# A change to a kernel

A Trainium2 kernel in raw Bass. Each change is traced through the code before it is run; then its result is given, and at the end why.

## The inputs

From the reference program:

~~~python
kernel_name = 'mk_flamingo_gated_d2_seqx_r8_d88a8e'
~~~

The reference program's inputs, by name, type and shape:

~~~text
x: float32 [4, 256, 256]
ctx_1024: float32 [4, 256, 128]
mask_BxS2_bf1: bool [4, 256]
g_xattn: float32 [2]
g_ffn: float32 [2]
L0_xattn_in_proj_w: float32 [256, 128]
L0_xattn_conv_w: float32 [256, 1, 4]
L0_xattn_conv_b: float32 [256]
L0_xattn_x_proj_w: float32 [40, 256]
L0_xattn_dt_proj_w: float32 [256, 8]
L0_xattn_dt_proj_b: float32 [256]
L0_xattn_A_log: float32 [256, 16]
L0_xattn_D: float32 [256]
L0_ffn_c_fc: float32 [256, 1024]
L0_ffn_c_proj: float32 [256, 1024]
L1_xattn_Wq: float32 [256, 2048]
L1_xattn_Wk: float32 [128, 1024]
L1_xattn_Wv: float32 [128, 1024]
L1_xattn_Wo: float32 [2048, 256]
L1_ffn_gate_w: float32 [64, 256]
L1_ffn_w_gate: float32 [64, 256, 128]
L1_ffn_w_up: float32 [64, 256, 128]
L1_ffn_w_down: float32 [64, 128, 256]
~~~

## The kernel

This version passes the check below. Parts that the changes do not touch are left out, as marked.

~~~python
from contextlib import ExitStack
import concourse.bass as bass
from concourse import mybir
F32 = mybir.dt.float32
BF16 = mybir.dt.bfloat16
U32 = mybir.dt.uint32
U8 = mybir.dt.uint8
ALU = mybir.AluOpType
ACT = mybir.ActivationFunctionType
AX = mybir.AxisListType
P = 128
NB, L, DM = 4, 256, 256
NT = NB * L // P
T = NB * L
DC = 128
ND = 2
NST, NTAP, RANK = 16, 4, 8
NPROJ = RANK + 2 * NST
HID = 1024
NH, NKV, HD = 16, 8, 128
NE, TOPK, CAP, FE = 64, 8, 128, 128
REC = DM + 2 * TOPK + 1
EPS = 1e-5
ROUND = 12582912.0
SLOTW = 3 * DM
NSLOT = 32
PRE = 10
WCOLS = NSLOT * SLOTW
KVCOL = WCOLS - 2 * NKV * T
def wait(eng, sem, value):
    if isinstance(value, int) and value <= 0:
        return
    eng.wait_ge(sem, value)
def run_steps(eng, count, unroll, stages, cuts=(), first=None):
    depth = max(lag for lag, _ in stages)
    def straight(steps):
        for s in steps:
            for lag, fn in stages:
                t = s - lag
                if 0 <= t < count:
                    fn(t, t % unroll, t // unroll, t)
# ... lines 42 to 57 left out
):
    stack = ExitStack()
    with stack:
        sem = lambda name: stack.enter_context(nc.semaphore(name))
        sbuf = lambda name, shape, dt=F32: stack.enter_context(nc.sbuf_tensor(name, shape, dt))
        NREC = NE * CAP
        xg_dram = nc.dram_tensor("dispatched", [NREC + T * TOPK, REC], F32, kind="Internal").ap()
        yk_dram = nc.dram_tensor("expert_out", [T * TOPK + NREC, DM], F32, kind="Internal").ap()
        ident = sbuf("ident", [P, P])
        identb = sbuf("identb", [P, P], BF16)
        tri = sbuf("tri", [P, P])
        ones = sbuf("ones", [P, P])
# ... lines 70 to 77 left out
        xres = sbuf("xres", [P, NT, DM])
# ... lines 79 to 82 left out
        NTMP = 23000
        NTAIL = 2700
        tmp = sbuf("tmp", [P, NTMP])
        def carver(area, size):
            at = [0]
            def take(cols, dt=F32, parts=P):
                n = cols if dt in (F32, U32) else (cols + 1) // 2 if dt == BF16 else (cols + 3) // 4
                a = at[0]
                at[0] += n
                assert at[0] <= size, (at[0], size)
                v = area[0:parts, a:a + n]
                return v if dt == F32 else v.bitcast(dt)
            return take
# ... lines 96 to 105 left out
        prod = sp_l
        upad = mt(ND * NB * (L + NTAP - 1)).rearrange("p (e b l) -> p e b l", e=ND, b=NB)
        xdbl = mt(T)
        ctxn = v2(mt(NT * DC), NT)
# ... lines 110 to 154 left out
        qT = ft(2 * HID, BF16).rearrange("p (r h t) -> p r h t", r=2, h=HID // P)
        w1q = v2(ft(ND * HID, BF16), ND)
        w2q = v2(rl[:, 0].bitcast(BF16), ND)
        w2T = v2(ft(HID // P * DM, BF16), HID // P)
        stf, mvf, rsf, sml, wsc = ft(16), ft(8), ft(4), ft(32), ft(16)
# ... lines 160 to 173 left out
        mx, nm, sume, rc = v2(ab(4), 2), v2(ab(4), 2), v2(ab(4), 2), v2(ab(4), 2)
        mask_sb = ab(NB * L, U8)
        maskb = v2(ab(NB * L), NB)
        mask_now = ab(L)
        valid = ab(NB)
        rec = v2(ab(2 * REC), 2)
        xTr = v2(ab(DM), ND)
# ... lines 181 to 208 left out
        ps = stack.enter_context(nc.psum_tensor("ps", [P, 8 * 512], F32))
        bank = lambda k, n=1: ps[:, 512 * k:512 * (k + n)]
# ... lines 211 to 226 left out
        scan_done, prod_done, prod_used = sem("scan_done"), sem("prod_done"), sem("prod_used")
        yz_done, yT_ps, x1_done = sem("yz_done"), sem("yT_ps"), sem("x1_done")
        dve_chain, pool_chain = sem("dve_chain"), sem("pool_chain")
        scale_done, wround_done = sem("scale_done"), sem("wround_done")
        wabs_done, wsum_ps, w1_done, w2_done, w2T_ps, w2T_sb = (sem("wabs_done"), sem("wsum_ps"), sem("w1_done"),
                                                                 sem("w2_done"), sem("w2T_ps"), sem("w2T_sb"))
        st_done, rstd_done, xn_done, xT_ps, hi_done, r1_done = (sem("st_done"), sem("rstd_done"), sem("xn_done"),
                                                                sem("xT_ps"), sem("hi_done"), sem("r1_done"))
# ... lines 235 to 266 left out
        NCONST = 18
        NKVG = 2 * NKV * T // 512
        KV_DVE = range(10, 20)
        def wait_kv(eng, g):
            by_dve = sum(i in KV_DVE for i in range(g + 1))
            wait(eng, kv_dve, by_dve)
            wait(eng, kv_act, g + 1 - by_dve)
        def kv_place(g):
            n, h = (g % 16) // 2, g % 2
            at = 2 + g % 2 if g < 20 else 2 - g % 2 if g < 26 else 1
            return (kT if g < 16 else vS)[:, n, 512 * h:512 * h + 512], bank(at)
        NU = 2 * NKV
        run_units = lambda eng, stages: run_steps(eng, NB * NU, NU, stages, first=NU)
        def tile_at(step, h, fn):
            return step - h, lambda t, r, q, low: fn(h, q, 2 * q + h) if r == h else None
        @block.sync
        def _(sp):
# ... lines 284 to 307 left out
            def load_experts(e, slot, signal):
                dst = weights[:, bass.ds(slot * SLOTW, 2 * SLOTW)]
                gu = dst[:, 0:4 * DM].rearrange("p (w g f) -> p w g f", g=2, f=FE)
                for g, w in enumerate((w_gate, w_up)):
                    sp.dma_start(gu[:, :, g, :], w[bass.ds(e, 2)].rearrange("a (c p) f -> p (a c) f", p=P)
                                 ).then_inc(signal, 16)
                sp.dma_start(v2(dst[:, 4 * DM:], 2), w_down[bass.ds(e, 2)].rearrange("a p f -> p a f")
                             ).then_inc(signal, 16)
            wq_cols = Wq.rearrange("(c p) n -> p c n", p=P)
            def load_wq(t, r, q, low):
                if r % 2:
                    return
                j = r // 2
                if low >= 4:
                    sp.wait_ge(q_ps, NKV * q + j - 1)
                sp.dma_start(wq_sb[:, j % 2], wq_cols[:, :, 2 * j * HD:(2 * j + 2) * HD]).then_inc(ld_wq[j % 2], 16)
            sp.wait_ge(x1_done, NB)
            for e in range(0, PRE, 2):
                load_experts(e, e, ld_preA)
# ... lines 327 to 329 left out
            run_units(sp, [(0, load_wq)])
            sp.wait_ge(x3_done, NB * NKV)
            for e in range(PRE, NSLOT, 2):
                load_experts(e, e, ld_preB)
            sp.wait_ge(init_done, 32)
            sp.wait_ge(dispatched, 16 * NT * TOPK)
            def load_xg(t, r, q, low):
                if r % 2:
                    return
                if low >= 8:
                    sp.wait_ge(xgT_ps, t - 6)
                    sp.wait_ge(row_done, t - 6)
                src = xg_dram[bass.ds(t * CAP, 2 * CAP), :].rearrange("(a p) f -> p a f", p=P)
                sp.dma_start(xg[:, r:r + 2, :], src).then_inc(xg_ld[r // 2], 16)
            def load_next(t, r, q, low):
                if low + NSLOT >= NE or r % 2 == 0:
                    return
                sp.wait_ge(yd_ps, t + 1)
                if low >= 8:
                    sp.wait_ge(w_ld[r // 2], 48 * q)
                load_experts(t - 1 + NSLOT, t - 1, w_ld[r // 2])
# ... lines 351 to 366 left out
        def _(pool):
            def unit(out_ap, step):
                return pool.affine_select(out=out_ap, in_=out_ap, compare_op=ALU.not_equal, fill=1.0, base=0,
                                          pattern=[[-1, P]], channel_multiplier=1)
# ... lines 371 to 377 left out
            pool.memset(ident[:, :], 0.0).then_inc(consts, 1)
            pool.memset(identb[:, :], 0.0).then_inc(consts, 1)
            pool.wait_ge(consts, 2)
            unit(ident[:, :], 1).then_inc(consts, 1)
            unit(identb[:, :], 1).then_inc(consts, 1)
            pool.memset(upad[:, :, :, 0:NTAP - 1], 0.0).then_inc(consts, 1)
            pool.memset(nhalf[:, :], -0.5).then_inc(consts, 1)
# ... lines 385 to 398 left out
            for e in range(ND):
                pool.memset(dA[:, e].rearrange("p (b l) -> p b l", b=NB)[:, :, 0:1], 0.0).then_inc(sel_done, 1)
            pool.memset(ones[:, :], 1.0).then_inc(consts, 1)
            pool.memset(tri[:, :], 1.0).then_inc(consts, 1)
# ... lines 403 to 417 left out
            def prods(t, r, q, low):
                for e in range(ND):
                    m = 2 * t + e
                    pool.wait_ge(scan_done, m + 1)
                    if e == 0:
                        pool.wait_ge(c_sb, t + 1)
                    wait(pool, prod_used, m - 1 if low > 0 or e > 0 else 0)
                    pool.tensor_tensor(prod[:, e], hst[:, e], csb[:, r], ALU.mult).then_inc(prod_done, 1)
            run_steps(pool, NST, 2, [(0, prods)])
            def rstd(src, dst, stats, tmp_count, signal, t):
                pool.wait_ge(stats, t + 1)
                pool.tensor_scalar(dst, src, EPS, None, ALU.add).then_inc(pool_chain, 1)
                tmp_count[0] += 1
                pool.wait_ge(pool_chain, tmp_count[0])
                pool.tensor_tensor(dst, dst, nhalf[:, 0:1], ALU.pow).then_inc(signal, 1)
            chain = [6]
            def rstd2(t, *_):
                r = t % 2
                wait(pool, xn_done, t - 1)
                rstd(mvf[:, 2 * r + 1:2 * r + 2], rsf[:, r:r + 1], st_done, chain, rstd_done, t)
            def square(t, *_):
                pool.wait_ge(relu_done, t + 1)
                wait(pool, qf_done, t - 1)
                pool.tensor_tensor(sq[:, t % 2], rl[:, t % 2], rl[:, t % 2], ALU.mult).then_inc(sq_done, 1)
            def rstd3(t, *_):
                r = t % 2
                wait(pool, xn3_done, t - 1)
                rstd(mv3[:, 2 * r + 1:2 * r + 2], rs3[:, r:r + 1], st3_done, chain, rstd3_done, t)
            run_steps(pool, NT, NT, [(6, rstd3), (0, rstd2), (2, square)])
            def vcopy(t, r, q, low):
                if r % 2:
                    return
                j = r // 2
                if low >= 4:
                    pool.wait_ge(pv_ps, t - 2)
                pool.tensor_copy(vbuf[:, j % 2], vS[:, bass.ds(2 * q, 2), j * HD:(j + 1) * HD]).then_inc(vb_done, 1)
            def rstd4(h, q, k):
                pool.wait_ge(st4_done, k + 1)
                pool.sem_inc(scatter_go, 1)
                pool.tensor_scalar(rmv[:, h, 2:3], rmv[:, h, 1:2], EPS, None, ALU.add).then_inc(rstd4_sum, 1)
                pool.wait_ge(rstd4_sum, k + 1)
                pool.tensor_tensor(rmv[:, h, 2:3], rmv[:, h, 2:3], nhalf[:, 0:1], ALU.pow).then_inc(rstd4_done, 1)
            def dispatch(ranks):
                def fn(h, q, k):
                    pool.wait_ge(loc_done, k + 1)
                    pool.sem_inc(scatter_go, 1)
                    for i in ranks:
                        pool.indirect_dma_start(xg_dram, bass.IndirectOffsetOnAxis(loc[:, h, i:i + 1], 0), rec[:, h, :],
                                                None).then_inc(dispatched, 16)
                    if h == 1 and ranks[-1] == TOPK - 1:
                        pool.wait_ge(dispatched, 16 * 2 * TOPK * (q + 1))
                        pool.sem_inc(rec_free, 1)
                return fn
# ... lines 471 to 476 left out
                             *(tile_at(27 + i, 0, dispatch(third[i])) for i in range(3)),
                             *(tile_at(29 + i, 1, dispatch(third[i])) for i in range(3))])
            def scatter(t, r, q, low):
                if low >= 4:
                    pool.wait_ge(scattered[r % 4], 16 * (2 * q + r // 4))
                pool.wait_ge(ysb_done, t + 1)
                pool.sem_inc(scatter_go, 1)
                pool.indirect_dma_start(yk_dram, bass.IndirectOffsetOnAxis(row[:, r], 0), ysb[:, r, :],
                                        None).then_inc(scattered[r % 4], 16)
            run_steps(pool, NE, 8, [(0, scatter)])
        @block.scalar
        def _(act):
            act.wait_ge(ld_gates, 32)
            act.activation(tg[:, :], gates[:, :], ACT.Tanh).then_inc(tanh_done, 1)
            act.wait_ge(ld_small, 16 * 3)
            act.wait_ge(ld_vec, 16 * 5)
            act.activation(aexp, alog, ACT.Exp).then_inc(a_exp, 1)
            for n in range(2):
                act.wait_ge(ctxT_ps, n + 1)
                act.activation(ctxT[:, 512 * n:512 * n + 512], bank(n), ACT.Copy).then_inc(ctxT_sb, 1)
            act.wait_ge(consts, 5)
            for g in range(4):
                e, h = g // 2, g % 2
                act.wait_ge(xin_ps, g + 1)
                act.activation(upad[:, e, 2 * h:2 * h + 2, NTAP - 1:], v2(bank(4 + g), 2), ACT.Copy).then_inc(upad_sb, 1)
            def kv_evac(*groups):
                for g in groups:
                    act.wait_ge(kv_ps, g + 1)
                    dst, src = kv_place(g)
                    act.activation(dst, src, ACT.Copy).then_inc(kv_act, 1)
            def gate(*tiles):
                for t in tiles:
                    act.activation(zs[:, t], xres[:, t, :], ACT.Silu, bias=nb1[:, t:t + 1],
                                   scale=rs1[:, t:t + 1]).then_inc(zs_done, 1)
            act.preload_act_table(ACT.Silu)
            kv_evac(0, 1, 2, 3)
            act.wait_ge(conv_done, 1)
            act.activation(u[:, 0], conv_acc[:, 0], ACT.Silu).then_inc(u_sb, 1)
            kv_evac(4, 5, 6, 7)
            act.wait_ge(conv_done, 2)
            act.activation(u[:, 1], conv_acc[:, 1], ACT.Silu).then_inc(u_sb, 1)
            kv_evac(8, 9)
            act.wait_ge(ln1_nb, 1)
            gate(0, 1)
            for h in range(2):
                act.wait_ge(xdbl_ps, h + 1)
                act.activation(xdbl[0:NPROJ, 512 * h:512 * h + 512], bank(h)[0:NPROJ, :],
                               ACT.Copy).then_inc(xdbl_sb, 1)
            gate(*range(2, NT))
            for e in range(ND):
                act.wait_ge(dt_ps, 2 * e + 2)
                act.activation(sp_z[:, e], bank(4 + 2 * e, 2), ACT.Abs, bias=dtb[:, e:e + 1]).then_inc(act_sp, 1)
                act.activation(dt[:, e], bank(4 + 2 * e, 2), ACT.Relu, bias=dtb[:, e:e + 1]).then_inc(act_sp, 1)
            for e in range(ND):
                act.wait_ge(act_sp, 4)
                act.activation(sp_z[:, e], sp_z[:, e], ACT.Exp, scale=-1.0).then_inc(act_sp, 1)
            for e in range(ND):
                act.wait_ge(act_sp, 6)
                act.activation(sp_l[:, e], sp_z[:, e], ACT.Ln, bias=1.0).then_inc(act_sp, 1)
            act.wait_ge(a_neg, 1)
            act.wait_ge(sel_done, 2)
            act.preload_act_table(ACT.Exp)
            def da(t, r, q, low):
                for e in range(ND):
                    m = 2 * t + e
                    wait(act, scan_done, m - 1 if low > 0 or e > 0 else 0)
                    if low == 0:
                        act.wait_ge(dt_done, e + 1)
                    bl = lambda ap: ap.rearrange("p (b l) -> p b l", b=NB)[:, :, 1:]
                    act.activation(bl(dA[:, e]), bl(dt[:, e]), ACT.Exp,
                                   scale=aneg[:, e, bass.ds(t, 1)]).then_inc(da_rdy, 1)
            def ccopy(t, r, q, low):
                act.wait_ge(c_rdy, t + 1)
                wait(act, prod_done, 2 * t - 2 if low > 1 else 0)
                act.activation(csb[:, r], bank(2, 2), ACT.Copy).then_inc(c_sb, 1)
            run_steps(act, NST, 2, [(0, da), (0, ccopy)])
            act.wait_ge(ld_mlp, 32)
            wait_kv(act, 15)
            for w in range(2):
                act.activation(wneg, wraw[:, w], ACT.Abs, accum_out=wsc[:, w:w + 1]).then_inc(wabs_done, 1)
                act.wait_ge(wabs_done, w + 1)
            act.wait_ge(scale_done, 1)
            for w in (1, 0):
                act.activation(wraw[:, w], wraw[:, w], ACT.Identity, bias=wsc[:, 8:9], scale=wsc[:, 4 + w:5 + w]
                               ).then_inc(wround_done, 1)
            kv_evac(20, 21, 22, 23, 24, 25)
            act.preload_act_table(ACT.Exp)
            for g in range(4):
                act.wait_ge(w2T_ps, g + 1)
                act.activation(w2T[:, 2 * g:2 * g + 2, :].rearrange("p a d -> p (a d)"),
                               bank(6).bitcast(BF16)[:, 0:512], ACT.Copy).then_inc(w2T_sb, 1)
            def x_high(t, *_):
                act.wait_ge(xT_ps, t + 1)
                wait(act, h_ps, t - 1)
                act.activation(xhi[:, t % 2].rearrange("p c t -> p (c t)"), bank(0)[:, 0:DM], ACT.Copy).then_inc(hi_done, 1)
            def x_middle(t, *_):
                act.wait_ge(r1_done, t + 1)
                act.activation(xmid[:, t % 2].rearrange("p c t -> p (c t)"), xr1[:, t % 2], ACT.Copy).then_inc(mid_done, 1)
            def relu(t, *_):
                r = t % 2
                act.wait_ge(h_ps, t + 1)
                wait(act, rs_done, t - 1)
                wait(act, sq_done, t - 1)
                act.activation(rl[:, r], bank(2 + 2 * r, 2), ACT.Relu).then_inc(relu_done, 1)
            def quantise(t, *_):
                r = t % 2
                act.wait_ge(rs_done, t + 1)
                act.wait_ge(sq_done, t + 1)
                wait(act, qb_done, t - 1)
                act.activation(qf[:, r], sq[:, r], ACT.Identity, bias=wsc[:, 8:9],
                               scale=sml[:, 8 * (t % 4) + 3:8 * (t % 4) + 4]).then_inc(qf_done, 1)
            def qT_evac(t, *_):
                act.wait_ge(qT_ps, t + 1)
                wait(act, o_ps, t - 1)
                act.activation(qT[:, t % 2].rearrange("p h t -> p (h t)"), bank(6).bitcast(BF16), ACT.Copy).then_inc(qT_sb, 1)
            def xT3_evac(t, *_):
                act.wait_ge(xT3_ps, t + 1)
                act.activation(xT[:, :, t * P:(t + 1) * P], v2(bank(1)[:, 0:DM], ND), ACT.Copy).then_inc(xT3_sb, 1)
            def last_values(t, *_):
                if t < NKVG - 26:
                    kv_evac(26 + t)
            run_steps(act, NT, NT, [(2, relu), (3, quantise), (6, xT3_evac), (0, x_high), (4, qT_evac), (0, x_middle),
                                    (0, last_values)])
            def q_evac(t, r, q, low):
                if r % 2:
                    return
                j = r // 2
                act.wait_ge(q_ps, NKV * q + j + 1)
                if low >= 4:
                    act.wait_ge(s_ps, t - 2)
                act.activation(qTh[:, j % 2].rearrange("p u t -> p (u t)"), bank(6), ACT.Copy).then_inc(q_sb, 1)
            def exps(t, r, q, low):
                r2 = r % 2
                act.wait_ge(nm_done, t + 1)
                if low >= 2:
                    act.wait_ge(pn_done, t - 1)
                for a in range(2):
                    act.activation(pe_[:, r2, a], sm[:, r2, a], ACT.Exp, bias=nm[:, r2, a:a + 1], scale=HD ** -0.5,
                                   accum_out=sume[:, r2, a:a + 1]).then_inc(exp_done, 1)
            def norm(t, r, q, low):
                r2 = r % 2
                act.wait_ge(rc_done, t + 1)
                if low >= 2:
                    act.wait_ge(pT_ps, t - 1)
                for a in range(2):
                    ins = act.activation(Pn[:, r2, a], pe_[:, r2, a], ACT.Copy, scale=rc[:, r2, a:a + 1])
                ins.then_inc(pn_done, 1)
            def pv_evac(t, r, q, low):
                j, uu = r // 2, r % 2
                act.wait_ge(pv_ps, t + 1)
                if low >= 4:
                    act.wait_ge(ao_ps, NKV * q + j - 1)
                act.activation(attT[:, j % 2, uu], bank(4)[:, uu * L:(uu + 1) * L], ACT.Copy).then_inc(att_sb, 1)
            def rT_evac(h, q, k):
                act.wait_ge(rT_ps, k + 1)
                if h == 1:
                    act.wait_ge(lg_ps, k)
                act.activation(xTr.rearrange("p c t -> p (c t)"), bank(5)[:, 0:DM], ACT.Copy).then_inc(rT_sb, 1)
            def rexp(h, q, k):
                act.wait_ge(rmax_done, k + 1)
                act.activation(rp[:, h], bank(5)[:, DM:DM + NE], ACT.Exp, bias=rsm[:, h, 0:1],
                               accum_out=rsm[:, h, 1:2]).then_inc(rexp_done, 1)
            act.preload_act_table(ACT.Exp)
            run_units(act, [(2, exps), (0, q_evac), (2, norm), (3, pv_evac), tile_at(22, 0, rT_evac),
                            tile_at(23, 0, rexp), tile_at(24, 1, rT_evac), tile_at(25, 1, rexp)])
            def xgT_evac(t, r, q, low):
                act.wait_ge(xgT_ps, t + 1)
                if low >= 2:
                    act.wait_ge(gu_ps, t - 1)
                act.activation(xgT[:, r % 2].rearrange("p c t -> p (c t)"), bank(r % 2)[:, 0:DM], ACT.Copy
                               ).then_inc(xgT_sb, 1)
            def silu(t, r, q, low):
                act.wait_ge(gu_ps, t + 1)
                if low >= 2:
                    act.wait_ge(h_done, t - 1)
                act.activation(sil[:, r % 2], bank(2 + r % 2)[:, 0:FE], ACT.Silu).then_inc(sil_done, 1)
            def hT_evac(t, r, q, low):
                act.wait_ge(hT_ps, t + 1)
                if low >= 2:
                    act.wait_ge(yd_ps, t - 1)
                act.activation(hT[:, r % 2], bank(4 + r % 2)[:, 0:CAP], ACT.Copy).then_inc(hT_sb, 1)
            act.preload_act_table(ACT.Silu)
            run_steps(act, NE, 8, [(0, xgT_evac), (1, silu), (2, hT_evac)])
        @block.tensor
        def _(pe):
# ... lines 662 to 675 left out
                             ident[0:NPROJ, 0:NPROJ])
                pe.transpose(bank(3)[0:RANK, 128 + e * P:128 + (e + 1) * P], dtp_n[:, e], ident[:, :])
                ins = pe.transpose(bank(3)[:, 384 + e * NE:384 + (e + 1) * NE], gate_n[0:NE, e * P:(e + 1) * P],
                                   ident[0:NE, 0:NE])
            ins.then_inc(smallT_ps, 1)
            pe.wait_ge(ctxT_sb, 2)
            pe.wait_ge(smallT_sb, 1)
            for g in range(4):
                e, h = g // 2, g % 2
                mm(bank(4 + g), inT[:, e * P:(e + 1) * P], ctxT[:, 512 * h:512 * h + 512], True, True).then_inc(xin_ps, 1)
            def kv(g):
                if g == 0:
                    pe.wait_ge(ld_kv, 32)
                if g < 2:
                    pe.wait_ge(smallT_sb, 2)
                else:
                    wait_kv(pe, g - 2 if g < 26 else g - 1)
                n, h = (g % 16) // 2, g % 2
                if g < 16:
                    a, b = wk_sb[:, n * HD:(n + 1) * HD], ctxT[:, 512 * h:512 * h + 512]
                else:
                    a, b = ctxT[:, n * P:(n + 1) * P], wv_sb[:, 512 * h:512 * h + 512]
                mm(kv_place(g)[1], a, b, True, True).then_inc(kv_ps, 1)
            for g in range(10):
                kv(g)
            pe.wait_ge(u_sb, 2)
            for h in range(2):
                for e in range(ND):
                    ins = mm(bank(h)[0:NPROJ, :], xpT[:, e], u[:, e, 512 * h:512 * h + 512], e == 0, e == 1)
                ins.then_inc(xdbl_ps, 1)
            kv(10)
            kv(11)
            pe.wait_ge(upad_sb, 4)
            pe.wait_ge(xdbl_sb, 2)
            for g in range(4):
                e, h = g // 2, g % 2
                mm(bank(4 + g), dtpT[0:RANK, e * P:(e + 1) * P], xdbl[0:RANK, 512 * h:512 * h + 512], True, True
                   ).then_inc(dt_ps, 1)
            for g in range(12, 20):
                kv(g)
            pe.wait_ge(dskm_done, 1)
            pe.wait_ge(act_sp, 4)
            for g in range(4):
                e, h = g // 2, g % 2
                mm(bank(4 + g), dskm[:, e], u[:, e, 512 * h:512 * h + 512], True, False, skip_group_check=True)
            pe.wait_ge(stacked, 32)
            wait_kv(pe, 19)
            pe.wait_ge(pool_chain, 5)
            def bc(t, r, q, low):
                if low > 0:
                    pe.wait_ge(dbu_done, 2 * t)
                for h in range(2):
                    ins = mm(bank(h), sel[0:3 * NPROJ, bass.ds(t * P, P)],
                             bc_stack[0:3 * NPROJ, 512 * h:512 * h + 512], True, True)
                ins.then_inc(b_rdy, 1)
                if low > 0:
                    pe.wait_ge(c_sb, t)
                for h in range(2):
                    ins = mm(bank(2 + h), sel[0:3 * NPROJ, bass.ds(t * P + NST * P, P)],
                             bc_stack[0:3 * NPROJ, 512 * h:512 * h + 512], True, True)
                ins.then_inc(c_rdy, 1)
            def y_add(e):
                def fn(t, r, q, low):
                    pe.wait_ge(prod_done, 2 * t + e + 1)
                    for h in range(2):
                        ins = mm(bank(4 + 2 * e + h), ident[:, :], prod[:, e, 512 * h:512 * h + 512], False,
                                 low == NST - 1, skip_group_check=True)
                    ins.then_inc(prod_used, 1)
                return fn
            run_steps(pe, NST, 2, [(0, bc), (2, y_add(1)), (1, y_add(0))])
            pe.wait_ge(wabs_done, 2)
            pe.wait_ge(c_sb, NST)
            mm(bank(3)[:, 0:2], ones[:, :], wsc[:, 0:2], True, True).then_inc(wsum_ps, 1)
            pe.wait_ge(dbu_done, 2 * NST)
            for g in range(20, 23):
                kv(g)
            pe.wait_ge(yz_done, 2)
            pe.wait_ge(scale_done, 1)
            wait_kv(pe, 22)
            for b in range(NB):
                for h in range(2):
                    for e in range(ND):
                        ins = pe.transpose(bank(b)[:, h * DM + e * P:h * DM + (e + 1) * P],
                                           dtu[:, e, b * L + h * P:b * L + (h + 1) * P], ident[:, :])
                ins.then_inc(yT_ps, 1)
            pe.wait_ge(x1_done, NB)
            for g in range(23, 26):
                kv(g)
            pe.wait_ge(w2_done, 1)
            for g in range(4):
                wait(pe, w2T_sb, g)
                for n in range(2):
                    for c in range(ND):
                        h = 2 * g + n
                        ins = pe.transpose(bank(6).bitcast(BF16)[:, n * DM + c * P:n * DM + (c + 1) * P],
                                           w2q[:, c, h * P:(h + 1) * P], identb[:, :])
                ins.then_inc(w2T_ps, 1)
            pe.wait_ge(w1_done, 1)
            pe.wait_ge(w2T_sb, 4)
            def x_turn(t, *_):
                pe.wait_ge(xn_done, t + 1)
                wait(pe, r1_done, t)
                for c in range(ND):
                    ins = pe.transpose(bank(0)[:, c * P:(c + 1) * P], xn[:, t % 2, c * P:(c + 1) * P], ident[:, :])
                ins.then_inc(xT_ps, 1)
            def hidden(t, *_):
                r = t % 2
                pe.wait_ge(lo_done, t + 1)
                wait(pe, relu_done, t - 1)
                for h in range(2):
                    n = 0
                    for part in (xhi, xmid, xlo):
                        for c in range(ND):
                            ins = mm(bank(2 + 2 * r + h), part[:, r, c], w1q[:, c, 512 * h:512 * h + 512],
                                     n == 0, n == 5)
                            n += 1
                ins.then_inc(h_ps, 1)
            def q_turn(t, *_):
                pe.wait_ge(qb_done, t + 1)
                wait(pe, qT_sb, t)
                for h in range(HID // P):
                    ins = pe.transpose(bank(6).bitcast(BF16)[:, h * P:(h + 1) * P], qb[:, t % 2, h * P:(h + 1) * P],
                                       identb[:, :])
                ins.then_inc(qT_ps, 1)
            def mlp_out(t, *_):
                pe.wait_ge(qT_sb, t + 1)
                wait(pe, x2_done, t)
                for h in range(HID // P):
                    ins = mm(bank(7)[:, 0:DM], qT[:, t % 2, h], w2T[:, h], h == 0, h == HID // P - 1)
                ins.then_inc(o_ps, 1)
            def x3_turn(t, *_):
                if t == 0:
                    wait_kv(pe, NKVG - 1)
                pe.wait_ge(xn3_done, t + 1)
                wait(pe, xT3_sb, t)
                for c in range(ND):
                    ins = pe.transpose(bank(1)[:, c * P:(c + 1) * P], xn3[:, t % 2, c * P:(c + 1) * P], ident[:, :])
                ins.then_inc(xT3_ps, 1)
            def last_values(t, *_):
                if t < NKVG - 26:
                    kv(26 + t)
            run_steps(pe, NT, NT, [(5, mlp_out), (4, q_turn), (6, x3_turn), (0, x_turn), (1, hidden), (0, last_values)])
            def q_proj(t, r, q, low):
                if r % 2:
                    return
                j = r // 2
                pe.wait_ge(ld_wq[j % 2], 16 * (NKV // 2 * q + j // 2 + 1))
                if low >= 2:
                    pe.wait_ge(q_sb, NKV * q + j)
                for uu in range(2):
                    for c in range(ND):
                        ins = mm(bank(6)[:, uu * L:(uu + 1) * L], wq_sb[:, j % 2, c, uu * HD:(uu + 1) * HD],
                                 xT[:, c, bass.ds(q * L, L)], c == 0, c == 1)
                ins.then_inc(q_ps, 1)
            def scores(t, r, q, low):
                j, uu = r // 2, r % 2
                pe.wait_ge(q_sb, NKV * q + j + 1)
                if low >= 2:
                    pe.wait_ge(smax_done, 2 * t - 2)
                for a in range(2):
                    ins = mm(bank(r % 2)[:, a * L:(a + 1) * L], qTh[:, j % 2, uu, a * P:(a + 1) * P],
                             kT[:, j, bass.ds(q * L, L)], True, True)
                ins.then_inc(s_ps, 1)
            def p_turn(t, r, q, low):
                pe.wait_ge(pn_done, t + 1)
                if low >= 2:
                    pe.wait_ge(pT_sb, t - 1)
                for a in range(2):
                    for c in range(2):
                        ins = pe.transpose(bank(2 + r % 2)[:, c * L + a * P:c * L + (a + 1) * P],
                                           Pn[:, r % 2, a, c * P:(c + 1) * P], ident[:, :])
                ins.then_inc(pT_ps, 1)
            def pv(t, r, q, low):
                j, uu = r // 2, r % 2
                pe.wait_ge(pT_sb, t + 1)
                pe.wait_ge(vb_done, NKV * q + j + 1)
                if low >= 1:
                    pe.wait_ge(att_sb, t)
                for c in range(2):
                    ins = mm(bank(4)[:, uu * L:(uu + 1) * L], vbuf[:, j % 2, c], pT[:, r % 2, c], c == 0, c == 1)
                ins.then_inc(pv_ps, 1)
            def att_out(t, r, q, low):
# ... lines 858 to 868 left out
            def r_turn(h, q, k):
                pe.wait_ge(rec_done, k + 1)
                if h == 1:
                    pe.wait_ge(rexp_done, k)
                for c in range(ND):
                    ins = pe.transpose(bank(5)[:, c * P:(c + 1) * P], rec[:, h, c * P:(c + 1) * P], ident[:, :])
                ins.then_inc(rT_ps, 1)
            def logits(h, q, k):
                pe.wait_ge(rT_sb, k + 1)
                for c in range(ND):
                    ins = mm(bank(5)[:, DM:DM + NE], xTr[:, c], gateT[:, c], c == 0, c == 1)
                ins.then_inc(lg_ps, 1)
            def positions(h, q, k):
                pe.wait_ge(fl_done, k + 1)
                pe.wait_ge(cum_done, k + 1)
                if h == 0:
                    pe.wait_ge(rexp_done, k + 2)
                else:
                    pe.wait_ge(pos_used, k)
                mm(bank(5)[:, DM + NE:DM + 2 * NE], tri[:, :], fl[:, h], True, False)
                mm(bank(5)[:, DM + NE:DM + 2 * NE], ones[:, :], cum, False, True).then_inc(pos_ps, 1)
# ... lines 890 to 894 left out
            def xg_turn(t, r, q, low):
                pe.wait_ge(xg_ld[r // 2], 16 * (q + 1))
                if low >= 2:
                    pe.wait_ge(xgT_sb, t - 1)
                for c in range(ND):
                    ins = pe.transpose(bank(r % 2)[:, c * P:(c + 1) * P], xg[:, r, c * P:(c + 1) * P], ident[:, :])
                ins.then_inc(xgT_ps, 1)
            def pair_at(t, r, low):
                return (t - r % 2 - (NSLOT if low >= NSLOT else 0)) * SLOTW
# ... lines 904 to 914 left out
            def h_turn(t, r, q, low):
                pe.wait_ge(h_done, t + 1)
                if low >= 2:
                    pe.wait_ge(hT_sb, t - 1)
                pe.transpose(bank(4 + r % 2)[:, 0:CAP], hh[:, r % 2], ident[:, :]).then_inc(hT_ps, 1)
            def down(t, r, q, low):
                pe.wait_ge(hT_sb, t + 1)
                if low >= 2:
                    pe.wait_ge(ysb_done, t - 1)
                mm(bank(6 + r % 2)[:, 0:DM], hT[:, r % 2],
                   weights[:, bass.ds(pair_at(t, r, low) + 4 * DM + r % 2 * DM, DM)], True, True).then_inc(yd_ps, 1)
# ... lines 926 to 930 left out
        def _(dve):
            chain = [0]
            def link(ins):
                chain[0] += 1
                ins.then_inc(dve_chain, 1)
                dve.wait_ge(dve_chain, chain[0])
# ... lines 937 to 952 left out
                                     op1=ALU.mult).then_inc(ln1_nb, 1)
            tap = lambda e, j: upad[:, e, :, j:j + L]
            cav = lambda e: conv_acc[:, e].rearrange("p (b l) -> p b l", b=NB)
            dve.wait_ge(ld_small, 16 * 3)
            dve.wait_ge(ld_vec, 16 * 5)
            dve.wait_ge(consts, 6)
            for e in range(ND):
                dve.wait_ge(upad_sb, 2 * e + 2)
                link(dve.tensor_scalar(cav(e), tap(e, NTAP - 1), cw[:, e, NTAP - 1:NTAP], cb[:, e:e + 1], ALU.mult,
                                       ALU.add))
                for j in range(NTAP - 1):
                    ins = dve.scalar_tensor_tensor(out=cav(e), in0=tap(e, j), scalar=cw[:, e, j:j + 1], in1=cav(e),
                                                   op0=ALU.mult, op1=ALU.add)
                    if j < NTAP - 2:
                        link(ins)
                ins.then_inc(conv_done, 1)
            dve.wait_ge(a_exp, 1)
            dve.tensor_scalar(aneg, aexp, -1.0, None, ALU.mult).then_inc(a_neg, 1)
            for e in range(ND):
                ins = dve.tensor_scalar(dskm[:, e], ident[:, :], dsk[:, e:e + 1], None, ALU.mult)
            ins.then_inc(dskm_done, 1)
            for g in (10, 11):
                dve.wait_ge(kv_ps, g + 1)
                dve.tensor_copy(*kv_place(g)).then_inc(kv_dve, 1)
            dve.wait_ge(xdbl_sb, 2)
            n = slice(0, NPROJ)
            dve.tensor_copy(bc_stack[n, :], xdbl[n, :]).then_inc(split_done, 1)
            dve.wait_ge(split_done, 1)
            link(dve.tensor_tensor(xdbl_r[n, :], xdbl[n, :], bc_stack[n, :], ALU.subtract))
            dve.tensor_copy(bc_mid[n, :], xdbl_r[n, :]).then_inc(split_done, 1)
            dve.wait_ge(split_done, 2)
            dve.tensor_tensor(bc_lo[n, :], xdbl_r[n, :], bc_mid[n, :], ALU.subtract).then_inc(split_done, 1)
            def kv_evac(*groups):
                for g in groups:
                    dve.wait_ge(kv_ps, g + 1)
                    dst, src = kv_place(g)
                    dve.tensor_copy(dst, src).then_inc(kv_dve, 1)
            dve.wait_ge(split_done, 3)
            kv_evac(12, 13, 14)
            for e in range(ND):
                dve.wait_ge(act_sp, 5 + e)
                link(dve.tensor_scalar(sp_d[:, e], sp_z[:, e], 1.0, -1.0, ALU.add, ALU.add))
                kv_evac(15 + 2 * e)
                link(dve.tensor_tensor(sp_d[:, e], sp_z[:, e], sp_d[:, e], ALU.subtract))
                kv_evac(16 + 2 * e)
            for e in range(ND):
                dve.wait_ge(act_sp, 7 + e)
                link(dve.tensor_tensor(sp_d[:, e], sp_d[:, e], sp_l[:, e], ALU.add))
                if e == 0:
                    kv_evac(19)
                dve.tensor_tensor(dt[:, e], dt[:, e], sp_d[:, e], ALU.add).then_inc(dt_done, 1)
                dve.wait_ge(dt_done, e + 1)
                link(dve.tensor_tensor(dtu[:, e], dt[:, e], u[:, e], ALU.mult))
            def dbu(t, r, q, low):
                dve.wait_ge(b_rdy, t + 1)
                for e in range(ND):
                    wait(dve, scan_done, 2 * t + e - 1 if low > 0 else 0)
                    dve.tensor_tensor(dBu[:, e], dtu[:, e], bank(0, 2), ALU.mult).then_inc(dbu_done, 1)
            def scan(t, r, q, low):
                for e in range(ND):
                    dve.wait_ge(dbu_done, 2 * t + e + 1)
                    dve.wait_ge(da_rdy, 2 * t + e + 1)
                    wait(dve, prod_done, 2 * t + e - 1 if low > 0 else 0)
                    dve.tensor_tensor_scan(hst[:, e], dA[:, e], dBu[:, e], 0.0, ALU.mult, ALU.add).then_inc(scan_done, 1)
            run_steps(dve, NST, 2, [(0, dbu), (0, scan)])
            dve.wait_ge(tanh_done, 1)
            link(dve.memset(wsc[:, 8:9], ROUND))
            dve.wait_ge(wsum_ps, 1)
            link(dve.tensor_scalar(wsc[:, 2:4], bank(3)[:, 0:2], 1.0 / (DM * HID), EPS, ALU.mult, ALU.max))
            dve.reciprocal(wsc[:, 4:6], wsc[:, 2:4]).then_inc(scale_done, 1)
            link(dve.tensor_tensor(wsc[:, 9:10], wsc[:, 2:3], wsc[:, 2:3], ALU.mult))
            link(dve.tensor_scalar(wsc[:, 6:7], wsc[:, 9:10], 255.0, None, ALU.mult))
            link(dve.tensor_tensor(wsc[:, 10:11], wsc[:, 3:4], tg[:, 2:3], ALU.mult))
            link(dve.tensor_scalar(wsc[:, 7:8], wsc[:, 10:11], 1.0 / 255.0, None, ALU.mult))
            def ternary(w, dst, turn, signal):
                dve.wait_ge(wround_done, turn)
                link(dve.tensor_scalar(wraw[:, w], wraw[:, w], ROUND + 1, ROUND - 1, ALU.min, ALU.max))
                dve.tensor_scalar(dst.rearrange("p c h -> p (c h)"), wraw[:, w], -ROUND, None, ALU.add
                                  ).then_inc(signal, 1)
            dve.wait_ge(zs_done, NT)
            for e in range(ND):
                dve.wait_ge(prod_used, 2 * NST - 1 + e)
                dve.tensor_tensor(v2(dtu[:, e], NB), v2(bank(4 + 2 * e, 2), NB), zs[:, e:NT:2, :], ALU.mult
                                  ).then_inc(yz_done, 1)
            ternary(1, w2q, 1, w2_done)
            for b in range(NB):
                dve.wait_ge(yT_ps, b + 1)
                xv = xres[:, 2 * b:2 * b + 2, :].rearrange("p a d -> p (a d)")
                dve.scalar_tensor_tensor(out=xv, in0=bank(b), scalar=tg[:, 0:1], in1=xv, op0=ALU.mult,
                                         op1=ALU.add).then_inc(x1_done, 1)
            ternary(0, w1q, 2, w1_done)
            dve.wait_ge(w1_done, 1)
            marks = {}
            def mark(name, ins):
                chain[0] += 1
                ins.then_inc(dve_chain, 1)
                marks[name] = chain[0]
            after = lambda name: dve.wait_ge(dve_chain, marks[name])
            v = lambda t, k: sml[:, 8 * (t % 4) + k:8 * (t % 4) + k + 1]
            def stats2(t, *_):
                mark("stats2", dve.bn_stats(stf[:, 8 * (t % 2):8 * (t % 2) + 6], xres[:, t, :]))
            def aggr2(t, *_):
                after("stats2")
                wait(dve, xn_done, t - 1)
                dve.bn_aggr(mvf[:, 2 * (t % 2):2 * (t % 2) + 2], stf[:, 8 * (t % 2):8 * (t % 2) + 6]).then_inc(st_done, 1)
            def norm2(t, *_):
                r = t % 2
                dve.wait_ge(rstd_done, t + 1)
                wait(dve, xT_ps, t - 1)
                dve.tensor_scalar(xn[:, r], xres[:, t, :], mvf[:, 2 * r:2 * r + 1], rsf[:, r:r + 1], ALU.subtract,
                                  ALU.mult).then_inc(xn_done, 1)
            def x_rest(t, *_):
                dve.wait_ge(hi_done, t + 1)
                wait(dve, mid_done, t - 1)
                dve.tensor_tensor(xr1[:, t % 2], bank(0)[:, 0:DM], xhi[:, t % 2].rearrange("p c t -> p (c t)"),
                                  ALU.subtract).then_inc(r1_done, 1)
            def x_low(t, *_):
                dve.wait_ge(mid_done, t + 1)
                wait(dve, h_ps, t - 1)
                dve.tensor_tensor(xlo[:, t % 2].rearrange("p c t -> p (c t)"), xr1[:, t % 2],
                                  xmid[:, t % 2].rearrange("p c t -> p (c t)"), ALU.subtract).then_inc(lo_done, 1)
            def row_max(t, *_):
                dve.wait_ge(relu_done, t + 1)
                wait(dve, qf_done, t - 3)
                wait(dve, x2_done, t - 3)
                mark("max", dve.tensor_reduce(v(t, 0), rl[:, t % 2], AX.X, ALU.max))
            def row_square(t, *_):
                after("max")
                mark("square", dve.tensor_tensor(v(t, 1), v(t, 0), v(t, 0), ALU.mult))
            def row_xmax(t, *_):
                after("square")
                mark("xmax", dve.tensor_scalar(v(t, 1), v(t, 1), wsc[:, 9:10], EPS, ALU.mult, ALU.max))
            def row_recip(t, *_):
                after("xmax")
                mark("recip", dve.reciprocal(v(t, 2), v(t, 1)))
            def row_scales(t, *_):
                after("recip")
                dve.tensor_scalar(v(t, 4), v(t, 1), wsc[:, 7:8], None, ALU.mult)
                dve.tensor_scalar(v(t, 3), v(t, 2), wsc[:, 6:7], None, ALU.mult).then_inc(rs_done, 1)
            def q_bf16(t, *_):
                dve.wait_ge(qf_done, t + 1)
                wait(dve, qT_ps, t - 1)
                dve.tensor_scalar(qb[:, t % 2], qf[:, t % 2], -ROUND, None, ALU.add).then_inc(qb_done, 1)
            def x2(t, *_):
                dve.wait_ge(o_ps, t + 1)
                dve.scalar_tensor_tensor(out=xres[:, t, :], in0=bank(7)[:, 0:DM], scalar=v(t, 4), in1=xres[:, t, :],
                                         op0=ALU.mult, op1=ALU.add).then_inc(x2_done, 1)
            def stats3(t, *_):
                dve.wait_ge(x2_done, t + 1)
                mark("stats3", dve.bn_stats(st3[:, 8 * (t % 2):8 * (t % 2) + 6], xres[:, t, :]))
            def aggr3(t, *_):
                after("stats3")
                dve.bn_aggr(mv3[:, 2 * (t % 2):2 * (t % 2) + 2], st3[:, 8 * (t % 2):8 * (t % 2) + 6]).then_inc(st3_done, 1)
            def norm3(t, *_):
                r = t % 2
                dve.wait_ge(rstd3_done, t + 1)
                wait(dve, xT3_ps, t - 1)
                dve.tensor_scalar(xn3[:, r], xres[:, t, :], mv3[:, 2 * r:2 * r + 1], rs3[:, r:r + 1],
                                  ALU.subtract, ALU.mult).then_inc(xn3_done, 1)
            run_steps(dve, NT, NT, [(0, stats2), (3, row_recip), (0, aggr2), (1, x_low), (3, row_scales), (4, q_bf16),
                                    (5, x2), (6, norm3), (0, norm2), (2, row_max), (5, stats3), (0, x_rest),
                                    (2, row_square), (5, aggr3), (2, row_xmax)])
            dve.wait_ge(ld_mask, 16)
            link(dve.tensor_scalar(maskb.rearrange("p b s -> p (b s)"), mask_sb, -1.0, 1e30, ALU.add, ALU.mult))
            link(dve.tensor_reduce(valid, maskb, AX.X, ALU.max))
            link(dve.tensor_scalar(valid, valid, -1.0, None, ALU.is_gt))
            dve.memset(cum, 0.0).then_inc(cum_done, 1)
            dve.wait_ge(consts, NCONST)
            def smax(t, r, q, low):
                r2 = r % 2
                if r == 0:
                    if low >= 2:
                        dve.wait_ge(smax_done, 2 * t)
                    dve.tensor_copy(mask_now, maskb[:, bass.ds(q, 1)].rearrange("p a s -> p (a s)")).then_inc(mask_done, 1)
                    dve.wait_ge(mask_done, q + 1)
                dve.wait_ge(s_ps, t + 1)
                if low >= 2:
# ... lines 1130 to 1136 left out
            def pT_evac(t, r, q, low):
                dve.wait_ge(pT_ps, t + 1)
                if low >= 2:
                    dve.wait_ge(pv_ps, t - 1)
                dve.tensor_copy(pT[:, r % 2].rearrange("p a s -> p (a s)"), bank(2 + r % 2)).then_inc(pT_sb, 1)
            def recips(t, r, q, low):
                r2 = r % 2
                dve.wait_ge(exp_done, 2 * t + 2)
                if low >= 2:
                    dve.wait_ge(pn_done, t - 1)
                dve.reciprocal(rc[:, r2], sume[:, r2]).then_inc(rc_raw, 1)
                dve.wait_ge(rc_raw, t + 1)
                dve.tensor_scalar(rc[:, r2], rc[:, r2], valid[:, bass.ds(q, 1)], None, ALU.mult).then_inc(rc_done, 1)
            def x3(t, r, q, low):
                if r % 2 == 0:
                    return
                j = r // 2
                dve.wait_ge(ao_ps, NKV * q + j + 1)
                if low >= 2:
                    dve.wait_ge(x3_done, NKV * q + j)
                xv = xres[:, bass.ds(2 * q, 2), :].rearrange("p a d -> p (a d)")
                dve.scalar_tensor_tensor(out=xv, in0=bank(7), scalar=tg[:, 1:2], in1=xv, op0=ALU.mult,
                                         op1=ALU.add).then_inc(x3_done, 1)
            LINKS = 24
            links = [0]
            def rlink(q, ins):
                links[0] += 1
                ins.then_inc(route_chain, 1)
                dve.wait_ge(route_chain, LINKS * q + links[0])
            xk = lambda k: xres[:, bass.ds(k, 1), :].rearrange("p a d -> p (a d)")
            def stats4(h, q, k):
                if h == 0:
                    links[0] = 0
                dve.wait_ge(rec_free, q + 1)
                dve.wait_ge(x3_done, NKV * (q + 1))
                dve.sem_inc(route_go, 1)
                rlink(q, dve.bn_stats(rst[:, h], xk(k)))
                dve.sem_inc(route_go, 1)
                dve.bn_aggr(rmv[:, h, 0:2], rst[:, h]).then_inc(st4_done, 1)
            def norm4(h, q, k):
                dve.wait_ge(rstd4_done, k + 1)
                dve.tensor_copy(rec[:, h, REC - 1:REC], tok8[:, bass.ds(k, 1)])
                dve.tensor_scalar(rec[:, h, 0:DM], xk(k), rmv[:, h, 0:1], rmv[:, h, 2:3], ALU.subtract, ALU.mult
                                  ).then_inc(rec_done, 1)
            def rmax(h, q, k):
                dve.wait_ge(lg_ps, k + 1)
                dve.tensor_reduce(rsm[:, h, 0:1], bank(5)[:, DM:DM + NE], AX.X, ALU.max, negate=True
                                  ).then_inc(rmax_done, 1)
            def choose(h, q, k):
                top_i, top_w = rec[:, h, DM:DM + TOPK], rec[:, h, DM + TOPK:DM + 2 * TOPK]
                dve.wait_ge(rexp_done, k + 1)
                rlink(q, dve.reciprocal(rsm[:, h, 2:3], rsm[:, h, 1:2]))
                rlink(q, dve.tensor_scalar(rp[:, h], rp[:, h], rsm[:, h, 2:3], None, ALU.mult))
                dve.sem_inc(route_go, 1)
                rlink(q, dve.max(top_w, rp[:, h]))
                dve.sem_inc(route_go, 1)
                rlink(q, dve.max_index(idxu[:, h], top_w, rp[:, h]))
                rlink(q, dve.tensor_copy(top_i, idxu[:, h]))
            def one_hot(h, q, k):
                top_i = rec[:, h, DM:DM + TOPK]
                rlink(q, dve.tensor_tensor(v2(oh[:, h], TOPK), iota_e[:, :].unsqueeze(1).to_broadcast([P, TOPK, NE]),
                                           top_i.unsqueeze(2).to_broadcast([P, TOPK, NE]), ALU.is_equal))
                dve.tensor_reduce(fl[:, h], oh[:, h].rearrange("p (k e) -> p e k", k=TOPK), AX.X, ALU.add
                                  ).then_inc(fl_done, 1)
            def place(h, q, k):
                dve.wait_ge(pos_ps, k + 1)
                dve.tensor_tensor(v2(ohp, TOPK), v2(oh[:, h], TOPK),
                                  bank(5)[:, DM + NE:DM + 2 * NE].unsqueeze(1).to_broadcast([P, TOPK, NE]), ALU.mult
                                  ).then_inc(pos_used, 1)
                dve.wait_ge(fl_done, k + 1)
                dve.tensor_tensor(cum, cum, fl[:, h], ALU.add).then_inc(cum_done, 1)
                dve.wait_ge(pos_used, k + 1)
                rlink(q, dve.tensor_reduce(posk, v2(ohp, TOPK), AX.X, ALU.add))
            def slots(h, q, k):
                drop = drop_row[:, bass.ds(k * TOPK, TOPK)]
                rlink(q, dve.scalar_tensor_tensor(out=locf, in0=rec[:, h, DM:DM + TOPK], scalar=float(CAP), in1=posk,
                                                  op0=ALU.mult, op1=ALU.add))
                rlink(q, dve.tensor_tensor(loc2, locf, drop, ALU.subtract))
                rlink(q, dve.scalar_tensor_tensor(out=locf, in0=posk, scalar=float(CAP), in1=loc2, op0=ALU.is_lt,
                                                  op1=ALU.mult))
                rlink(q, dve.tensor_tensor(loc[:, h], locf, drop, ALU.add))
                dve.sem_inc(loc_done, 1)
# ... lines 1219 to 1245 left out
            def gated(t, r, q, low):
                dve.wait_ge(sil_done, t + 1)
                if low >= 2:
                    dve.wait_ge(hT_ps, t - 1)
                dve.tensor_tensor(hh[:, r % 2], sil[:, r % 2], bank(2 + r % 2)[:, FE:2 * FE], ALU.mult
                                  ).then_inc(h_done, 1)
            def weigh(t, r, q, low):
                dve.wait_ge(yd_ps, t + 1)
                dve.wait_ge(row_done, t + 1)
                dve.tensor_scalar(ysb[:, r], bank(6 + r % 2)[:, 0:DM], wsl[:, r], None, ALU.mult).then_inc(ysb_done, 1)
# ... lines 1256 to 1263 left out
_INS = ['x', 'ctx_1024', 'mask_BxS2_bf1', 'g_xattn', 'g_ffn', 'L0_xattn_in_proj_w', 'L0_xattn_conv_w',
# ... lines 1265 to 1267 left out
def kernel(**inputs):
# ... lines 1269 to 1274 left out
    for name in _INS:
        a = _np.ascontiguousarray(inputs[name])
        arrays[f"in_{name}"] = a
        args.append(nc.dram_tensor(f"in_{name}", a.shape, _mybir.dt.from_np(a.dtype), kind="ExternalInput").ap())
    args.append(nc.dram_tensor("out_0", (NB, L, DM), F32, kind="ExternalOutput").ap())
# ... lines 1280 to 1283 left out
~~~

## The check

Each version is built for the chip and then run in the instruction-level simulator with its race detector on. The run must end, and the outputs must be finite and agree with the reference within bounds. A version can fail by a data race, a semaphore race, a deadlock, NaN or inf, wrong values, a read of memory that it has not written, or a refusal by the build. The simulator fills memory that was never written with NaN and refuses most reads of bytes that still belong to an earlier tile.

## Change 1, to the kernel above

~~~diff
--- before.py
+++ after.py
@@ -559,12 +559,13 @@
             for w in (1, 0):
                 act.activation(wraw[:, w], wraw[:, w], ACT.Identity, bias=wsc[:, 8:9], scale=wsc[:, 4 + w:5 + w]
                                ).then_inc(wround_done, 1)
-            kv_evac(20, 21, 22, 23, 24, 25)
-            act.preload_act_table(ACT.Exp)
+                if w == 1:
+                    kv_evac(20, 21, 22)
             for g in range(4):
                 act.wait_ge(w2T_ps, g + 1)
                 act.activation(w2T[:, 2 * g:2 * g + 2, :].rearrange("p a d -> p (a d)"),
-                               bank(6).bitcast(BF16)[:, 0:512], ACT.Copy).then_inc(w2T_sb, 1)
+                               bank(6 + g % 2).bitcast(BF16)[:, 0:512], ACT.Copy).then_inc(w2T_sb, 1)
+            kv_evac(23, 24, 25)
             def x_high(t, *_):
                 act.wait_ge(xT_ps, t + 1)
                 wait(act, h_ps, t - 1)
@@ -758,18 +759,18 @@
                         ins = pe.transpose(bank(b)[:, h * DM + e * P:h * DM + (e + 1) * P],
                                            dtu[:, e, b * L + h * P:b * L + (h + 1) * P], ident[:, :])
                 ins.then_inc(yT_ps, 1)
+            pe.wait_ge(w2_done, 1)
+            for g in range(4):
+                wait(pe, w2T_sb, g - 1)
+                for n in range(2):
+                    for c in range(ND):
+                        h = 2 * g + n
+                        ins = pe.transpose(bank(6 + g % 2).bitcast(BF16)[:, n * DM + c * P:n * DM + (c + 1) * P],
+                                           w2q[:, c, h * P:(h + 1) * P], identb[:, :])
+                ins.then_inc(w2T_ps, 1)
             pe.wait_ge(x1_done, NB)
             for g in range(23, 26):
                 kv(g)
-            pe.wait_ge(w2_done, 1)
-            for g in range(4):
-                wait(pe, w2T_sb, g)
-                for n in range(2):
-                    for c in range(ND):
-                        h = 2 * g + n
-                        ins = pe.transpose(bank(6).bitcast(BF16)[:, n * DM + c * P:n * DM + (c + 1) * P],
-                                           w2q[:, c, h * P:(h + 1) * P], identb[:, :])
-                ins.then_inc(w2T_ps, 1)
             pe.wait_ge(w1_done, 1)
             pe.wait_ge(w2T_sb, 4)
             def x_turn(t, *_):
@@ -1035,12 +1036,12 @@
                 dve.tensor_tensor(v2(dtu[:, e], NB), v2(bank(4 + 2 * e, 2), NB), zs[:, e:NT:2, :], ALU.mult
                                   ).then_inc(yz_done, 1)
             ternary(1, w2q, 1, w2_done)
+            ternary(0, w1q, 2, w1_done)
             for b in range(NB):
                 dve.wait_ge(yT_ps, b + 1)
                 xv = xres[:, 2 * b:2 * b + 2, :].rearrange("p a d -> p (a d)")
                 dve.scalar_tensor_tensor(out=xv, in0=bank(b), scalar=tg[:, 0:1], in1=xv, op0=ALU.mult,
                                          op1=ALU.add).then_inc(x1_done, 1)
-            ternary(0, w1q, 2, w1_done)
             dve.wait_ge(w1_done, 1)
             marks = {}
             def mark(name, ins):
~~~

### Trace

1. Hunks.
 - ACT: `kv_evac(20, 21, 22)` moves between the two `wround_done` activations; `preload_act_table(ACT.Exp)` goes; the w2T evacuations read `bank(6 + g % 2)`; `kv_evac(23, 24, 25)` follows them.
 - PE: the w2T transposes move ahead of `pe.wait_ge(x1_done, NB)` and kv 23–25, alternate banks 6 and 7, and wait `w2T_sb, g - 1`.
 - DVE: `ternary(0, w1q, 2, w1_done)` moves ahead of the four x1 operations. Buffers: wraw, w1q, xres, banks 0–3.

2. Does the new ACT order deadlock? ACT raises `wround_done` to 1, then waits `kv_ps` 21–23. PE kv(20) waits for groups through 18, kv(21) through 19, kv(22) through 20, and group 20 is evacuated first in the new call. So kv_ps reaches 23, and ACT raises `wround_done` to 2. DVE's ternary(1) needs 1 and ternary(0) needs 2; both arrive. PE passes `wait_kv(pe, 22)`, `yz_done` 2 and `w2_done` 1. The w2T loop needs only ACT's w2T evacuations. x1 needs `yT_ps`, issued earlier. kv(23) then waits for groups through 21, already evacuated; kv(24) waits 22; kv(25) waits 23, evacuated after w2T. No cycle.

3. Does the two-bank w2T rotation overwrite an unread bank? g=0 writes bank 6 and g=1 bank 7 without a positive wait; g=2 waits `w2T_sb` 1, the evacuation of bank 6; g=3 waits 2, that of bank 7. ACT reads in g order with `w2T_ps, g + 1`. The earlier reader of banks 6 and 7 is the yz multiply for e=1; `pe.wait_ge(yz_done, 2)` stands before. Later users `q_turn` and `mlp_out` come after `pe.wait_ge(w2T_sb, 4)`. Each group is 512 bf16, 1 KiB, within a bank. Closed.

4. kv 23–25 use banks 1, 2, 1, and the x1 operations read banks 0–3. `x1_done, NB` still precedes these matmuls. The removed table preload carries no data or semaphore. Nothing wrong there.

5. Does the earlier w1q write hit live bytes? While ternary(0) now runs, PE may still transpose `dtu`, as the `yT_ps` waits come later on DVE. Whether w1q shares columns with dtu depends on allocations left out, so this stays open. w2T is written only after `w2T_ps`, which follows the dtu transposes on PE, so it cannot meet that read.

6. What did ternary(0), standing after x1, order on DVE? The old sequence was four x1 operations writing xres, then ternary(0)'s `link(...)`, which waits on `dve_chain` for an operation issued after them, then `dve.wait_ge(w1_done, 1)`, and then stats2. The queue's x1 results were behind those waits.

7. New sequence: ternary(0) raises w1_done; x1 for b=0,1,2,3 follows, each waiting only `yT_ps, b + 1`; then `dve.wait_ge(w1_done, 1)` concerns the operation before x1 and says nothing of x1. In step 0 of the pipeline, the stages with lag above 0 have t negative, so the first operation is `stats2(0)`: `dve.bn_stats(stf[...], xres[:, t, :])` with t=0. It has no wait. It reads xres tile 0, which x1 b=0 writes through `xres[:, 2 * b:2 * b + 2, :]`.

8. Could another wait cover it? DVE never waits on `x1_done` here; SP and PE do. The `yT_ps` waits for b=1..3 come from PE transposes that precede PE's `x1_done` wait. Thus x1 b=0 to stats2(0) has only program order. The Trainium skill's Vector page says the DRAIN between operations does not make a same-engine read-after-write safe without a semaphore, though it adds that one intervening operation removed the stale read on the chip. Three operations intervene here; issue order still records no completion. The printed code guards separated pairs too: aggr2 uses `after("stats2")`, stats3 waits `x2_done`, place waits `pos_used` across an intervening add.

9. Later tiles: aggr2(0) waits for stats2(0)'s mark, an operation behind all four x1 operations, so stats2(1) onward is behind a wait. Only the first read of xres is exposed.

10. Weighing: semaphore counts and bank rotation hold. The unordered xres write by x1 b=0 and read by stats2(0) occurs on every schedule. A possible w1q/dtu overlap would be the same kind of fault. The expected result is a data race report on xres; numerical values would probably be right, which leaves some room for a pass if the detector accepts distance on one queue.

Verdict before the run: it fails with a data race (chance of passing: 12 in 100).

### Result

The version failed with a data race.

~~~text
RaceCondition: Single-core race (core 0)
READ(xres) without proper synchronization with prior op WRITE(xres) which is DVE instruction #134, but this READ is only synchronized with DVE instructions through #133.
Prior Instruction I-4938 : DVE TensorScalarPtr wait:S[yT_ps]>=1 out=[dt.float32@xres_set:[[2048, 128], [1, 512]]] in=[dt.float32@ps_set:[[4096, 128], [1, 512]], dt.float32@tg_set:[[4, 128], [1, 1]], dt.float32@xres_set:[[2048, 128], [1, 512]]] op0=AluOpType.mult reverse0=False op1=AluOpType.add reverse1=False apply_transpose=False is_tensor_scalar_addr=False is_scalar_tensor_tensor=True is_tensor_tensor_scan=False negate_second_output=False  update:S[x1_done]++1
Current Instruction I-4946 : DVE BNStats wait:S[w1_done]>=1 out=[dt.float32@tmp_set+19264:[[23000, 128], [1, 6]]] in=[dt.float32@xres_set:[[2048, 128], [1, 256]]]  update:S[dve_chain]++1
~~~

## Trying a fix

Steps 6 to 8 hold. The prior write is I-4938, the DVE operation for b=0, #134, waiting `yT_ps` 1 and raising `x1_done`. The reader I-4946 is stats2(0), which waits only `w1_done` 1 and so is ordered through #133. DVE needs a wait for `x1_done` at NB.

~~~diff
--- before.py
+++ after.py
@@ -1044,4 +1044,5 @@
                                          op1=ALU.add).then_inc(x1_done, 1)
             dve.wait_ge(w1_done, 1)
+            dve.wait_ge(x1_done, NB)
             marks = {}
             def mark(name, ins):
~~~

The four x1 operations raise `x1_done` to NB = 4, so the wait orders every xres write before stats2(0). Their own waits need only PE transposes already issued ahead of the w2T loop, so no cycle arises. The w1q and dtu overlap of step 5 remains unproved, but the run reached stats2 with no report on it. Banks 6 and 7 and kv 23 to 25 recount cleanly. A fault later in the pipeline is the remaining risk. Chance of passing: 91 in 100.

The patched version passed the check.

The pass confirms that the added wait clears the reported race and that no second fault lay behind it in the simulator; the patched version was not run on a chip. The patch cures the fault and keeps all of change 1. `stats2(0)` now waits for all four x1 operations, although it reads only the tile that b=0 writes. No other printed place needs the same mend.

## Why change 1 failed

The checker counts an earlier DVE operation as complete for a later one only through a semaphore wait that reaches it or an explicit drain. In the kernel before the change, `dve.wait_ge(w1_done, 1)` and the `link` inside ternary(0) waited for operations issued behind x1, and so covered the x1 results too.

On a chip (not run) harm is unlikely: the Trainium skill's Vector engine page measured stale same-engine reads, and one intervening DVE operation removed them; here three intervene. The page reports measurements, not a guarantee, and the checker is stricter.

The trace in hindsight. The trace's forecast was right, and steps 6 to 8 decided it.

Recounted: kv 23–25 use banks 1, 2, 1; kv(25) waits through group 23; the w2T waits at g=2 and g=3 are 1 and 2; three x1 operations lie between write and read.

Step 5 rested on left-out allocations and stayed open. The patched version keeps the early ternary(0), so its pass settles the w1q/dtu doubt for the simulator only. Step 7 leans on the partly unseen `run_steps`; the message confirms that BNStats comes first. The pass does not test step 9, because the added wait orders all four x1 writes before every later DVE read of xres; step 9 rests on the mark that aggr2(0) waits for. Step 10's doubt about distance on one queue is settled: three intervening operations do not satisfy the detector.

To carry over. When a block is moved ahead of other work on the same engine, check whether a wait on that block's semaphore was also ordering the results of the operations it used to follow, and find the first operation that reads or overwrites those results and is no longer behind a wait that covers them.
